# A change to a kernel

A Trainium2 kernel in Tile. Each change is traced through the code before it is run; then its result is given, and at the end why.

## The inputs

From the reference program:

~~~python
kernel_name = 'mk_adaln_ffn_d1_seqx_r4_6cd185'
~~~

The reference program's inputs, by name, type and shape:

~~~text
x: float32 [64, 64, 1024]
itok_B_0_15: int32 [64]
L0_cond_weights: float32 [16, 64, 64]
L0_ffn_qweight: int32 [1024, 768]
L0_ffn_weight_scale: float32 [1024, 1]
L0_ffn_weight_zero_point: float32 [1024, 1]
L0_ffn_bias: float32 [1024]
~~~

## The kernel

This version passes the check below.

~~~python
from contextlib import ExitStack
import concourse.bass as bass
import concourse.tile as tile
from concourse import mybir
from concourse.bass import ds, ts
from concourse._compat import with_exitstack
F32 = mybir.dt.float32
F16 = mybir.dt.float16
BF = mybir.dt.bfloat16
I32 = mybir.dt.int32
U16 = mybir.dt.uint16
AF = mybir.ActivationFunctionType
ALU = mybir.AluOpType
AX = mybir.AxisListType
QUNIT = 2.0**-24
SUMS = 2.0**-13
LARGEST = 4.0
LEAST = 2.0**-100
EXPONENT = 0x7F800000
@with_exitstack
def adaln_ffn(ctx: ExitStack, tc: tile.TileContext, x, cond, cw, qw, ws, wz, bias, out):
    nc = tc.nc
    B, C, T = x.shape
    _, NK, D = cw.shape
    N = qw.shape[2]
    P = 128
    NP = B // 2
    NG = NP // 2
    KT = T // P
    LO, HI = slice(0, C), slice(C, P)
    WARM = 40
    xf = x.rearrange("(i j) c t -> (j c) i t", j=2)
    of = out.rearrange("(i j) c t -> (j c) i t", j=2)
    const = ctx.enter_context(tc.tile_pool(name="const", bufs=1))
    xp = ctx.enter_context(tc.tile_pool(name="xp", bufs=8))
    ap = ctx.enter_context(tc.tile_pool(name="ap", bufs=2))
    hp = ctx.enter_context(tc.tile_pool(name="hp", bufs=2))
    sp = ctx.enter_context(tc.tile_pool(name="sp", bufs=4))
    unpacking = ExitStack()
    qp = unpacking.enter_context(tc.tile_pool(name="qp", bufs=3))
    ps_s = ctx.enter_context(tc.tile_pool(name="ps_s", bufs=2, space=bass.MemoryType.PSUM))
    ps_o = [ctx.enter_context(tc.tile_pool(name="ps_" + n, bufs=1, space=bass.MemoryType.PSUM)) for n in ("h", "a")]
    ctx.enter_context(tc.manual_schedule())
    ctx.enter_context(nc.allow_low_precision("bounds of magnitudes alone"))
    xts = {}
    def load_pair(p, ts_=slice(0, T)):
        g, i = divmod(p, 2)
        if g not in xts:
            xts[g] = xp.tile([P, 2, T], F32, name="xt")
        nc.sync.dma_start(xts[g][:, i, ts_], xf[:, p, ts_])
    def load_x(g):
        xts[g] = xp.tile([P, 2, T], F32, name="xt")
        nc.sync.dma_start(xts[g], xf[:, 2 * g : 2 * g + 2, :])
    qr = qp.tile([P, 4, N], U16, name="qr", bufs=1)
    qv = qw.rearrange("h (w p) n -> p h w n", p=P)
    def load_q(w, n=1):
        nc.sync.dma_start(qr[:, w : w + n, :], qv[:, w // 2, w % 2 : w % 2 + n, :])
    w32 = const.tile([P, NK, D], F32, name="w32")
    cb = const.tile([NK, B], I32, name="cb")
    zsb = const.tile([P, N], F32, name="zsb")
    zsc = const.tile([P, N], F32, name="zsc")
    scb = const.tile([P, N], F32, name="scb")
    bib = const.tile([P, N], F32, name="bib")
    nc.scalar.dma_start(cb, cond.partition_broadcast(NK))
    ahead = const.tile([NK, 2, 16], F32, name="ahead")
    nc.scalar.dma_start(ahead[:, 0, :], x[0:4, 0 : C : C // 4, 0:16].rearrange("b c t -> (b c) t"))
    nc.scalar.dma_start(ahead[:, 1, :].bitcast(U16), qw[0, 0 : 2 * P : P // 8, 0:32])
    nc.sync.dma_start(w32[LO], cw[LO])
    load_pair(0, slice(0, T // 2))
    load_pair(0, slice(T // 2, T))
    load_pair(1)
    load_q(0)
    load_q(1)
    load_q(2, 2)
    load_pair(2)
    nc.sync.dma_start(w32[HI], cw[HI])
    nc.sync.dma_start(zsb, wz.rearrange("n o -> (n o)").partition_broadcast(P))
    load_pair(3)
    nc.sync.dma_start(scb, ws.rearrange("n o -> (n o)").partition_broadcast(P))
    load_x(2)
    load_x(3)
    nc.sync.dma_start(bib, bias.partition_broadcast(P))
    dummy = const.tile([P, P], BF, name="dummy")
    nc.vector.memset(dummy, 1.0)
    one = const.tile([P, 2], F32, name="one")
    nc.vector.memset(one, 0.0)
    nc.scalar.activation(one, one, AF.Copy, bias=1.0)
    wbd = const.tile([P, 2, P], F32, name="wbd")
    nc.gpsimd.memset(wbd, 0.0)
    ones = const.tile([P, P], BF, name="ones")
    nc.gpsimd.memset(ones, 0.0)
    for h in (LO, HI):
        nc.gpsimd.memset(ones[h, h], SUMS)
    all_ones = const.tile([P, P], BF, name="all_ones")
    nc.gpsimd.memset(all_ones, SUMS)
    half = const.tile([P, 2], F32, name="half")
    nc.gpsimd.memset(half, 0.0)
    for j, h in enumerate((LO, HI)):
        nc.gpsimd.memset(half[h, j : j + 1], 1.0)
    spread = const.tile([P, P], BF, name="spread")
    nc.gpsimd.memset(spread, LARGEST)
    kio_i = const.tile([NK, 1], I32, name="kio_i")
    nc.gpsimd.iota(kio_i, pattern=[[0, 1]], base=0, channel_multiplier=1)
    kio = const.tile([NK, 1], F32, name="kio")
    nc.vector.tensor_copy(kio, kio_i)
    off = const.tile([P, P], I32, name="off")
    nc.gpsimd.iota(off, pattern=[[1, P]], base=0, channel_multiplier=-1)
    eye = const.tile([P, P], BF, name="eye")
    nc.vector.tensor_scalar(eye, off, 0, None, ALU.is_equal)
    def powers(sums, up, down, least=True):
        if least:
            nc.vector.tensor_scalar(sums, sums, LEAST, None, ALU.max)
        nc.vector.tensor_scalar(
            down.bitcast(I32), sums.bitcast(I32), EXPONENT, EXPONENT, ALU.bitwise_and, ALU.bitwise_xor
        )
        nc.vector.tensor_scalar(up.bitcast(I32), sums.bitcast(I32), EXPONENT, None, ALU.bitwise_and)
    q16 = const.tile([P, KT, N], U16, name="q16")
    qT = q16.bitcast(F16)
    def unpack(kt, n=1):
        w = kt if kt < 2 else kt - 2 if kt < 6 else kt - 4
        to, of_ = q16[:, kt : kt + n, :], qr[:, w : w + n, :]
        if kt in (2, 3, 6, 7):
            nc.vector.tensor_scalar(to, of_, 6 if kt < 4 else 8, 63, ALU.logical_shift_right, ALU.bitwise_and)
        else:
            nc.vector.tensor_scalar(to, of_, 63, None, ALU.bitwise_and)
    tab = const.tile([P, NK, 2, D], F16, name="tab")
    wupb = const.tile([P, NP], F32, name="wupb")
    wdn = const.tile([P, NK], F32, name="wdn")
    wsc = qp.tile([P, NK, D], F32, name="wsc", bufs=1)
    wmx = const.tile([P, P], BF, name="wmx")
    nc.gpsimd.memset(wmx, 0.0)
    hot = const.tile([P, B], BF, name="hot")
    nc.gpsimd.memset(hot, 0.0)
    tmp = {}
    def weights_largest():
        nc.vector.tensor_reduce(wmx[LO, 0:NK], w32[LO], AX.X, ALU.max, apply_absolute_value=True)
    def weights_turn():
        pt = ps_s.tile([P, C], F32, name="pt", tag="s")
        nc.tensor.matmul(pt, lhsT=wmx, rhs=eye[:, LO], start=True, stop=True)
        tmp["pt"] = pt
    def weights_diagonal():
        most = const.tile([P, 1], F32, name="most")
        nc.vector.tensor_reduce(most, tmp["pt"], AX.X, ALU.max)
        diag = const.tile([P, NK], BF, name="diag")
        nc.vector.tensor_scalar(diag, eye[:, 0:NK], most[:, 0:1], None, ALU.mult)
        tmp["diag"] = diag
    def weights_bounds():
        pw = ps_s.tile([P, NK], F32, name="pw", tag="s")
        nc.tensor.matmul(pw, lhsT=spread, rhs=tmp["diag"], start=True, stop=True)
        tmp["pw"] = pw
    def weights_powers():
        powers(tmp["pw"], tmp["pw"], wdn)
    def weights_scaled():
        nc.gpsimd.tensor_tensor(wsc, w32, wdn.unsqueeze(2).to_broadcast([P, NK, D]), ALU.mult)
    def weights_high():
        nc.scalar.copy(tab[:, :, 0, :], wsc)
    def weights_low():
        nc.vector.tensor_tensor(tab[:, :, 1, :], wsc, tab[:, :, 0, :], ALU.subtract)
    def weights_hot():
        nc.vector.tensor_scalar(hot[0:NK, :], cb, kio[:, 0:1], None, ALU.is_equal)
    def weights_own():
        up_k = tmp["pw"]
        nc.vector.tensor_tensor(up_k, up_k, eye[:, 0:NK], ALU.mult)
        tmp["up_1"] = const.tile([P, 1], F32, name="up_1")
        nc.vector.tensor_reduce(tmp["up_1"], up_k, AX.X, ALU.add)
    def weights_up():
        tmp["up_w"] = const.tile([P, P], BF, name="up_w")
        nc.vector.tensor_scalar(tmp["up_w"], spread, tmp["up_1"][:, 0:1], None, ALU.mult)
    def weights_of_batches():
        pb_ = ps_s.tile([P, B], F32, name="pb_", tag="s")
        nc.tensor.matmul(pb_, lhsT=tmp["up_w"], rhs=hot, start=True, stop=True)
        for j, h in enumerate((LO, HI)):
            nc.vector.tensor_scalar(
                wupb[h], pb_.rearrange("p (i j) -> p i j", j=2)[h, :, j], 1.0 / LARGEST, None, ALU.mult
            )
    wsts = {}
    conditions = {}
    def conditions_of(p, eng=nc.sync):
        conditions[p] = [
            eng.value_load(cb[0:1, 2 * p + j : 2 * p + j + 1], min_val=0, max_val=NK - 1) for j in range(2)
        ]
    def select_pair(p, eng=nc.sync):
        g, i = divmod(p, 2)
        if i == 0:
            wsts[g] = sp.tile([P, 2, 2, 2, D], F16, name="wst")
        if p not in conditions:
            conditions_of(p, eng)
        for j, k in enumerate(conditions[p]):
            to, of_ = wsts[g][:, i, :, j, :], tab[:, ds(k, 1), :, :].rearrange("p o a d -> p (o a) d")
            if eng is nc.sync:
                eng.dma_start(to, of_)
            else:
                eng.tensor_copy(to, of_)
    def select(g):
        for p in (2 * g, 2 * g + 1):
            select_pair(p)
    st = {}
    BOTH = slice(0, 2)
    def magnitudes(g, i):
        if g not in st:
            st[g] = {
                "l1": sp.tile([P, 2], BF, name="l1"),
                "u": sp.tile([P, 2], F32, name="u"),
                "hs": sp.tile([P, 2], F32, name="hs"),
                "xs": sp.tile([P, 2], F32, name="xs"),
                "up": sp.tile([P, 2], F32, name="up"),
                "down": sp.tile([P, 2], F32, name="down"),
                "hf": ap.tile([P, 2, T], F16, name="hf"),
                "lf": ap.tile([P, 2, T], F16, name="lf"),
                "xa": ap.tile([P, 2, 2, T], F16, name="xa"),
            }
        junk = ap.tile([P, T], BF, name="junk", bufs=1)
        nc.scalar.activation(junk, xts[g][:, i, :], AF.Abs, accum_out=st[g]["l1"][:, i : i + 1])
    def bounds(g, sl=BOTH):
        pl = ps_s.tile([P, 2], F32, name="pl", tag="s")
        nc.tensor.matmul(pl[:, sl], lhsT=ones, rhs=st[g]["l1"][:, sl], start=True, stop=True)
        st[g]["pl"] = pl
    def scales(g, sl=BOTH):
        powers(st[g]["pl"][:, sl], st[g]["up"][:, sl], st[g]["down"][:, sl])
    def unscales(g):
        nc.vector.scalar_tensor_tensor(st[g]["u"], st[g]["up"], 0.25 / QUNIT, wupb[:, 2 * g : 2 * g + 2], ALU.mult, ALU.mult)
    def scales_in_full(g):
        pl = st[g]["pl"]
        powers(pl, pl, st[g]["down"])
        nc.vector.scalar_tensor_tensor(st[g]["u"], pl, 0.25 / QUNIT, wupb[:, 2 * g : 2 * g + 2], ALU.mult, ALU.mult)
    ALL = slice(0, T)
    HALVES = [slice(0, T // 2), slice(T // 2, T)]
    def split_1(g, i, ts_=ALL, sums=None):
        nc.scalar.activation(
            st[g]["hf"][:, i, ts_],
            xts[g][:, i, ts_],
            AF.Copy,
            scale=st[g]["down"][:, i : i + 1],
            accum_out=st[g]["xs"][:, i : i + 1] if sums is None else sums,
        )
    def split_2(g, i, ts_=ALL):
        nc.vector.scalar_tensor_tensor(
            st[g]["lf"][:, i, ts_],
            xts[g][:, i, ts_],
            st[g]["down"][:, i : i + 1],
            st[g]["hf"][:, i, ts_],
            ALU.mult,
            ALU.subtract,
        )
    HALVES_OF = ((LO, HI), (HI, LO))
    def stacked_high(g, i):
        s = slice(i, i + 1)
        for j, (h, _) in enumerate(HALVES_OF):
            nc.scalar.activation(
                st[g]["xa"][h, i, j], xts[g][h, i], AF.Copy, scale=st[g]["down"][h, s], accum_out=st[g]["xs"][h, s]
            )
    def stacked_low(g, i, j):
        h, o = HALVES_OF[j]
        xa = st[g]["xa"]
        nc.vector.scalar_tensor_tensor(
            xa[o, i, j], xts[g][h, i], st[g]["down"][h, i : i + 1], xa[h, i, j], ALU.mult, ALU.subtract
        )
    def stack_high(g, sl=BOTH, ts_=ALL):
        hf, xa = st[g]["hf"], st[g]["xa"]
        nc.sync.dma_start(xa[LO, sl, 0, ts_], hf[LO, sl, ts_])
        nc.sync.dma_start(xa[HI, sl, 1, ts_], hf[HI, sl, ts_])
    def stack_low(g, sl=BOTH, ts_=ALL):
        lf, xa = st[g]["lf"], st[g]["xa"]
        nc.sync.dma_start(xa[HI, sl, 0, ts_], lf[LO, sl, ts_])
        nc.sync.dma_start(xa[LO, sl, 1, ts_], lf[HI, sl, ts_])
    def sums_high(g):
        st[g]["xh"] = sp.tile([P, 2, 2], F16, name="xh")
        for j, h in enumerate((LO, HI)):
            nc.scalar.copy(st[g]["xh"][h, :, j], st[g]["xs"][h, :])
    def sums_low(g, eng):
        xs, xh = st[g]["xs"], st[g]["xh"]
        for j, (h, o) in enumerate(((LO, HI), (HI, LO))):
            if eng is not nc.scalar:
                eng.tensor_tensor(xh[o, :, j], xs[h, :], xh[h, :, j], ALU.subtract)
                continue
            for i in range(2):
                s = slice(i, i + 1)
                nc.scalar.activation(xh[o, s, j], xh[h, s, j], AF.Identity, bias=xs[h, s], scale=-1.0)
    def feature_sums(g):
        xh = st[g]["xh"]
        pu = ps_s.tile([P, 2, 2], F32, name="pu", tag="s")
        for i in range(2):
            for a in range(2):
                nc.tensor.matmul(
                    pu[:, i, :],
                    lhsT=wsts[g][:, i, a].rearrange("p j d -> p (j d)"),
                    rhs=xh[:, i, :],
                    start=(a == 0),
                    stop=(a == 1),
                )
        st[g]["pu"] = pu
    def unscale_sums(g):
        for j, h in enumerate((LO, HI)):
            nc.vector.scalar_tensor_tensor(
                st[g]["hs"][h, :], st[g]["pu"][h, :, j], QUNIT, st[g]["u"][h, :], ALU.mult, ALU.mult
            )
    xm = {}
    wm = const.tile([P, 2, 2], F32, name="wm")
    pb = const.tile([P, 2, 3, 2], BF, name="pb")
    st[0] = {n: const.tile([P, 2], F32, name=n + "0") for n in ("xs", "u", "hs")}
    updown = const.tile([P, 2, 2, 2], F32, name="updown")
    def early_select(p, j, eng):
        h = (LO, HI)[j]
        k = eng.value_load(cb[0:1, 2 * p + j : 2 * p + j + 1], min_val=0, max_val=NK - 1)
        to, of_ = wbd[h, p, h], w32[LO, ds(k, 1), :].rearrange("p o d -> p (o d)")
        if eng is nc.scalar:
            eng.copy(to, of_)
        else:
            eng.tensor_copy(to, of_)
    def early_weights(p):
        wl = const.tile([P, 1], F32, name=f"wl{p}")
        nc.vector.tensor_reduce(wl, wbd[:, p, :], AX.X, ALU.max, apply_absolute_value=True)
        nc.vector.tensor_scalar(wm[:, p, :], half, wl[:, 0:1], None, ALU.mult)
    def early_sums(p):
        junk = ap.tile([P, T], BF, name="junk", bufs=1)
        nc.scalar.activation(junk, xts[0][:, p, :], AF.Copy, accum_out=st[0]["xs"][:, p : p + 1])
    def early_magnitudes(p, n, ts_, eng):
        xm[p, n] = const.tile([P, 1], F32, name=f"xm{p}{n}")
        if eng is nc.scalar:
            junk = ap.tile([P, T], BF, name="junk", bufs=1)
            nc.scalar.activation(junk[:, ts_], xts[0][:, p, ts_], AF.Abs, accum_out=xm[p, n])
        else:
            nc.vector.tensor_reduce(xm[p, n], xts[0][:, p, ts_], AX.X, ALU.max, apply_absolute_value=True)
    def early_rows(p, n):
        nc.vector.tensor_scalar(pb[:, p, n, :], wm[:, p, :], xm[p, n][:, 0:1], LEAST, ALU.mult, ALU.max)
    def early_bounds(p, parts):
        pl = ps_s.tile([P, 2], F32, name="pl", tag="s")
        for n in range(parts):
            nc.tensor.matmul(pl, lhsT=all_ones, rhs=pb[:, p, n, :], start=(n == 0), stop=(n == parts - 1))
        tmp["pl"] = pl
    def early_scales(p):
        powers(tmp["pl"], updown[:, p, 0, :], updown[:, p, 1, :], least=False)
    def early_unscales(p):
        for j, h in enumerate((LO, HI)):
            nc.vector.tensor_scalar(st[0]["u"][h, p : p + 1], updown[h, p, 0, j : j + 1], 0.5 / QUNIT, None, ALU.mult)
    def early_stage1(p, ph, kts=range(KT)):
        for kt in kts:
            nc.tensor.matmul(
                ph[:, kt % ph.shape[1], :, :], lhsT=xts[0][:, p, ts(kt, P)], rhs=wbd[:, p, :], start=True, stop=True
            )
    def early_high(p, ph, kts):
        if p not in hs_pair:
            hs_pair[p] = [hp.tile([P, KT, P], F16, name="hh"), hp.tile([P, KT, P], F16, name="hl")]
        for j, h in enumerate((LO, HI)):
            nc.scalar.activation(
                hs_pair[p][0][:, kts, h], ph[:, :, j, :], AF.Copy, scale=updown[:, p, 1, j : j + 1]
            )
    def early_low(p, ph, kts):
        hh, hl = hs_pair[p]
        for j, h in enumerate((LO, HI)):
            nc.vector.scalar_tensor_tensor(
                hl[:, kts, h], ph[:, :, j, :], updown[:, p, 1, j : j + 1], hh[:, kts, h], ALU.mult, ALU.subtract
            )
    def early_feature_sums(p):
        s = slice(p, p + 1)
        pu = ps_s.tile([P, 1], F32, name="pu", tag="s")
        nc.tensor.matmul(pu, lhsT=wbd[:, p, :], rhs=st[0]["xs"][:, s], start=True, stop=True)
        nc.vector.tensor_copy(st[0]["hs"][:, s], pu)
    def early_zero_points(p):
        g, i = divmod(p, 2)
        zt = ap.tile([P, N], F32, name="zt", bufs=3)
        nc.scalar.activation(zt, zsb, AF.Copy, scale=st[g]["hs"][:, i : i + 1])
        tmp["zt", p] = zt
    def early_minus(p):
        g, i = divmod(p, 2)
        nc.vector.scalar_tensor_tensor(
            pos[p], pos[p], st[g]["u"][:, i : i + 1], tmp["zt", p], ALU.mult, ALU.subtract
        )
    def early_res(p):
        tmp["res", p] = late.tile([P, N], F32, name=f"res{p}")
        nc.vector.tensor_tensor(tmp["res", p], pos[p], scb, ALU.mult)
    def early_out(p):
        early_minus(p)
        early_res(p)
    def early_add(p):
        g, i = divmod(p, 2)
        xt = xts[g][:, i, :]
        nc.gpsimd.tensor_tensor(xt, xt, tmp["res", p], ALU.add)
    hs_pair = {}
    def stage1(p):
        g, i = divmod(p, 2)
        ph = ps_o[0].tile([P, KT, 2, D], F32, name="ph")
        for kt in range(KT):
            for j in range(2):
                for a in range(2):
                    nc.tensor.matmul(
                        ph[:, kt, j, :],
                        lhsT=st[g]["xa"][:, i, j, ts(kt, P)],
                        rhs=wsts[g][:, i, a, j, :],
                        start=(a == 0),
                        stop=(a == 1),
                    )
        return ph.rearrange("p k j d -> p k (j d)")
    def stage1_high(p, ph, kts=slice(0, KT)):
        if p not in hs_pair:
            hs_pair[p] = [hp.tile([P, KT, P], F16, name="hh"), hp.tile([P, KT, P], F16, name="hl")]
        nc.scalar.copy(hs_pair[p][0][:, kts, :], ph[:, kts, :])
    def stage1_low(p, ph, kts=slice(0, KT)):
        hh, hl = hs_pair[p]
        nc.vector.tensor_tensor(hl[:, kts, :], ph[:, kts, :], hh[:, kts, :], ALU.subtract)
    pos = {}
    def products(po, p, kts, ks, cols, at):
        for kt in kts:
            for k in ks:
                for c, a in zip(cols, at):
                    nc.tensor.matmul(
                        po[:, a],
                        lhsT=hs_pair[p][k][:, kt, :],
                        rhs=qT[:, kt, c],
                        start=(kt == 0 and k == 0),
                        stop=(kt == KT - 1 and k == 1),
                    )
    BANKS = [slice(0, 512), slice(512, N)]
    def stage2_tiles(p, kts, ks=range(2)):
        if p not in pos:
            pos[p] = ps_o[1 + p % 2].tile([P, N], F32, name="po", tag="po")
        products(pos[p], p, kts, ks, BANKS, BANKS)
    def stage2_bank(p, n, ks=range(2), kts=range(KT)):
        if p not in pos:
            pos[p] = ps_o[1 + p % 2].tile([P, N], F32, name="po", tag="po")
        for k in ks:
            products(pos[p], p, kts, [k], [BANKS[n]], [BANKS[n]])
    def stage2(p):
        for n in range(2):
            stage2_bank(p, n)
    def add_bias(p):
        g, i = divmod(p, 2)
        xt = xts[g][:, i, :]
        nc.gpsimd.tensor_tensor(xt, xt, bib, ALU.add)
    def zero_points(p):
        g, i = divmod(p, 2)
        zt = ap.tile([P, N], F32, name="zt", bufs=3)
        nc.scalar.activation(zt, zsc, AF.Copy, scale=st[g]["hs"][:, i : i + 1])
        xt = xts[g][:, i, :]
        nc.gpsimd.tensor_tensor(xt, xt, zt, ALU.subtract)
    def scale_out(p, cols=slice(0, N), po=None):
        g, i = divmod(p, 2)
        po = pos[p][:, cols] if po is None else po
        nc.vector.scalar_tensor_tensor(po, po, st[g]["u"][:, i : i + 1], scb[:, cols], ALU.mult, ALU.mult)
    def accumulate(p, cols=slice(0, N), po=None):
        g, i = divmod(p, 2)
        po = pos[p][:, cols] if po is None else po
        nc.vector.tensor_tensor(xts[g][:, i, cols], po, xts[g][:, i, cols], ALU.add)
    def store(p, cols=slice(0, N)):
        g, i = divmod(p, 2)
        nc.sync.dma_start(of[:, p, cols], xts[g][:, i, cols])
    pc = ps_s.tile([P, P], F32, name="pc", tag="s")
    FIRST, SECOND = slice(0, 1), slice(1, 2)
    LOWER, UPPER = slice(0, KT // 2), slice(KT // 2, KT)
    for _ in range(WARM):
        nc.tensor.matmul(pc, lhsT=dummy, rhs=dummy, start=True, stop=True)
    early = ExitStack()
    ps_e = early.enter_context(tc.tile_pool(name="ps_e", bufs=2, space=bass.MemoryType.PSUM))
    ph0a, ph0b = [ps_e.tile([P, KT // 2, 2, D], F32, name="ph0") for _ in range(2)]
    ph1 = ps_o[0].tile([P, KT, 2, D], F32, name="ph")
    early_select(0, 0, nc.gpsimd)
    early_select(0, 1, nc.scalar)
    early_select(1, 0, nc.gpsimd)
    early_select(1, 1, nc.gpsimd)
    for n in range(2, 8):
        conditions_of(n, nc.gpsimd)
    weights_largest()
    early_weights(0)
    early_magnitudes(0, 0, slice(0, T // 2), nc.scalar)
    early_stage1(0, ph0a, range(0, 4))
    early_rows(0, 0)
    early_magnitudes(0, 1, slice(T // 2, 3 * T // 4), nc.vector)
    early_magnitudes(0, 2, slice(3 * T // 4, T), nc.scalar)
    early_rows(0, 1)
    early_rows(0, 2)
    early_weights(1)
    early_stage1(0, ph0b, range(4, KT))
    early_bounds(0, 3)
    early_scales(0)
    early_high(0, ph0a, LOWER)
    early_high(0, ph0b, UPPER)
    early_stage1(1, ph1)
    unpack(0)
    unpack(1)
    early_low(0, ph0a, LOWER)
    early_magnitudes(1, 0, ALL, nc.scalar)
    stage2_tiles(0, range(0, 2), [0])
    unpack(2, 2)
    early_low(0, ph0b, UPPER)
    early_rows(1, 0)
    weights_turn()
    weights_diagonal()
    weights_hot()
    unpack(4, 2)
    stage2_tiles(0, range(0, 2), [1])
    unpack(6, 2)
    early_sums(0)
    early_sums(1)
    stage2_tiles(0, range(2, 4))
    weights_bounds()
    early_bounds(1, 1)
    early_scales(1)
    weights_powers()
    weights_scaled()
    weights_own()
    magnitudes(1, 0)
    early_high(1, ph1, slice(0, KT))
    stage2_tiles(0, range(4, 6))
    bounds(1, FIRST)
    scales(1, FIRST)
    early_low(1, ph1, slice(0, KT))
    early.close()
    ps_o.append(ctx.enter_context(tc.tile_pool(name="ps_b", bufs=1, space=bass.MemoryType.PSUM)))
    stacked_high(1, 0)
    for j in range(2):
        stacked_low(1, 0, j)
    weights_high()
    stage2_tiles(0, range(6, KT))
    early_feature_sums(0)
    early_feature_sums(1)
    magnitudes(1, 1)
    early_zero_points(0)
    early_unscales(0)
    weights_up()
    weights_low()
    unpacking.close()
    late = ctx.enter_context(tc.tile_pool(name="late", bufs=1))
    select_pair(2, nc.gpsimd)
    nc.gpsimd.tensor_tensor(zsc, zsb, scb, ALU.mult)
    for n in range(3, 8):
        select_pair(n, nc.gpsimd)
    stage2_tiles(1, range(0, 4), [0])
    stage2_tiles(1, range(0, 4), [1])
    bounds(1, SECOND)
    scales(1, SECOND)
    early_minus(0)
    early_res(0)
    stage2_tiles(1, range(4, 7))
    stacked_high(1, 1)
    stacked_low(1, 1, 0)
    ph = stage1(2)
    stage1_high(2, ph, LOWER)
    stage1_high(2, ph, UPPER)
    early_zero_points(1)
    stage2_tiles(1, range(7, KT))
    magnitudes(2, 0)
    magnitudes(2, 1)
    stage1_low(2, ph)
    stacked_low(1, 1, 1)
    weights_of_batches()
    unscales(1)
    early_unscales(1)
    sums_high(1)
    sums_low(1, nc.gpsimd)
    early_minus(1)
    stage2_bank(2, 0, [0])
    stage2_bank(2, 1, [0])
    ph = stage1(3)
    stage1_high(3, ph)
    bounds(2)
    feature_sums(1)
    scales(2)
    unscales(2)
    unscale_sums(1)
    early_res(1)
    split_1(2, 0)
    stack_high(2, FIRST)
    split_2(2, 0)
    stack_low(2, FIRST)
    split_1(2, 1)
    stack_high(2, SECOND)
    stage1_low(3, ph)
    stage2_bank(2, 0, [1])
    stage2_bank(2, 1, [1])
    split_2(2, 1)
    stack_low(2, SECOND)
    sums_high(2)
    sums_low(2, nc.gpsimd)
    early_zero_points(2)
    magnitudes(3, 0)
    magnitudes(3, 1)
    load_x(4)
    add_bias(5)
    add_bias(4)
    early_zero_points(3)
    LATE = {5 + 2 * n: ((add_bias, early_add)[n % 2], n // 2) for n in range(8)}
    def window(p):
        g, i = divmod(p, 2)
        if p == 3:
            stage2_bank(p, 0)
        if p + 1 < NP:
            ph = stage1(p + 1)
        if i == 1 and g + 2 < NG:
            bounds(g + 2)
        if i == 1 and g + 1 < NG:
            feature_sums(g + 1)
        if p - 1 < 4:
            early_out(p - 1)
        else:
            scale_out(p - 1)
        if i == 1 and g + 2 < NG:
            scales_in_full(g + 2)
        if i == 1 and g + 1 < NG:
            unscale_sums(g + 1)
        if p + 1 < NP:
            stage1_high(p + 1, ph)
        if p - 1 >= 4:
            accumulate(p - 1)
            store(p - 1)
        if p + 1 < NP:
            stage1_low(p + 1, ph)
        if i == 0:
            if g + 3 < NG:
                load_x(g + 3)
            if g + 1 < NG:
                sums_high(g + 1)
                sums_low(g + 1, nc.scalar)
            if g + 2 < NG:
                magnitudes(g + 2, 0)
                magnitudes(g + 2, 1)
            if g + 1 < NG:
                add_bias(p + 2)
                add_bias(p + 3)
            if g + 2 < NG:
                select(g + 2)
        else:
            if g + 2 < NG:
                for n in range(2):
                    split_1(g + 2, n)
                    split_2(g + 2, n)
                for sl in (FIRST, SECOND) if p == 3 else (BOTH,):
                    stack_high(g + 2, sl)
                    stack_low(g + 2, sl)
            if g + 1 < NG:
                zero_points(p + 1)
                zero_points(p + 2)
        if p in LATE:
            what, n = LATE[p]
            what(n)
            if what is early_add:
                store(n)
        if p == 3:
            stage2_bank(p, 1)
        elif p < NP - 1:
            stage2(p)
    for p in range(3, NP):
        window(p)
    p = NP - 1
    for cols, pool, tag in ((slice(0, 512), ps_o[2], "po"), (slice(512, 768), ps_o[0], "ph"), (slice(768, N), ps_o[1], "po")):
        po = pool.tile([P, cols.stop - cols.start], F32, name="pe", tag=tag)
        products(po, p, range(KT), range(2), [cols], [slice(0, cols.stop - cols.start)])
        scale_out(p, cols, po)
        accumulate(p, cols, po)
        store(p, cols)
_FIELDS = 4
def _by_field(a):
    return a.reshape(*a.shape[:-1], -1, _FIELDS).swapaxes(-1, -2).reshape(a.shape)
def _by_feature(a):
    return a.reshape(*a.shape[:-1], _FIELDS, -1).swapaxes(-1, -2).reshape(a.shape)
def _twice(a):
    return a[None].repeat(2, 0).transpose(0, 2, 1, 3).reshape(-1, len(a), a.shape[2])
def _words(a):
    b = a.astype("<i4", copy=False).reshape(len(a), -1, 3).view("u1").reshape(len(a), -1, 12)
    b = b[..., [0, 1, 4, 8, 5, 9, 2, 3, 6, 7, 10, 11]]
    return _by_field(b.copy().view("<u2").transpose(2, 1, 0))
_LAYOUTS = {
    "x": _by_field,
    "itok_B_0_15": lambda a: a,
    "L0_cond_weights": _twice,
    "L0_ffn_qweight": _words,
    "L0_ffn_weight_scale": lambda a: _by_field(a[:, 0])[:, None],
    "L0_ffn_weight_zero_point": lambda a: _by_field(a[:, 0])[:, None],
    "L0_ffn_bias": _by_field,
}
_OUTS = [((64, 64, 1024), "float32")]
def kernel(**inputs):
    import numpy as _np
    import concourse.bacc as _bacc
    import concourse.tile as _tile
    from concourse import mybir as _mybir
    from concourse.bass_utils import run_bass_kernel_spmd as _run
    nc = _bacc.Bacc("TRN2", target_bir_lowering=False, num_devices=1)
    arrays, args = {}, []
    for name, layout in _LAYOUTS.items():
        a = _np.ascontiguousarray(layout(_np.ascontiguousarray(inputs[name])))
        arrays[f"in_{name}_dram"] = a
        args.append(nc.dram_tensor(f"in_{name}_dram", a.shape, _mybir.dt.from_np(a.dtype), kind="ExternalInput").ap())
    for i, (shape, dtype) in enumerate(_OUTS):
        dt = _mybir.dt.from_np(_np.dtype(dtype))
        args.append(nc.dram_tensor(f"out_{i}_dram", shape, dt, kind="ExternalOutput").ap())
    with _tile.TileContext(nc) as tc:
        adaln_ffn(tc, *args)
    r = _run(nc, [arrays], core_ids=[0])
    got = tuple(_np.ascontiguousarray(_by_feature(_np.asarray(r.results[0][f"out_{i}_dram"]))) for i in range(len(_OUTS)))
    return got[0]
~~~

## The check

Each version is built for the chip and then run in the instruction-level simulator with its race detector on. The run must end, and the outputs must be finite and agree with the reference within bounds. A version can fail by a data race, a semaphore race, a deadlock, NaN or inf, wrong values, a read of memory that it has not written, or a refusal by the build. The simulator fills memory that was never written with NaN and refuses most reads of bytes that still belong to an earlier tile. Tile gives a tile its slot at its first write; tiles of one tag take their slots in the order in which the code first writes them, while other ready work may be reordered; a deadlock over slots is found when the kernel is built.

## Change 1, to the kernel above

~~~diff
--- before.py
+++ after.py
@@ -356,22 +356,12 @@
         pu = ps_s.tile([P, 1], F32, name="pu", tag="s")
         nc.tensor.matmul(pu, lhsT=wbd[:, p, :], rhs=st[0]["xs"][:, s], start=True, stop=True)
         nc.vector.tensor_copy(st[0]["hs"][:, s], pu)
-    def early_zero_points(p):
-        g, i = divmod(p, 2)
-        zt = ap.tile([P, N], F32, name="zt", bufs=3)
-        nc.scalar.activation(zt, zsb, AF.Copy, scale=st[g]["hs"][:, i : i + 1])
-        tmp["zt", p] = zt
-    def early_minus(p):
-        g, i = divmod(p, 2)
+    def early_out(p):
+        g, i = divmod(p, 2)
+        tmp["res", p] = late.tile([P, N], F32, name=f"res{p}")
         nc.vector.scalar_tensor_tensor(
-            pos[p], pos[p], st[g]["u"][:, i : i + 1], tmp["zt", p], ALU.mult, ALU.subtract
+            tmp["res", p], pos[p], st[g]["u"][:, i : i + 1], scb, ALU.mult, ALU.mult
         )
-    def early_res(p):
-        tmp["res", p] = late.tile([P, N], F32, name=f"res{p}")
-        nc.vector.tensor_tensor(tmp["res", p], pos[p], scb, ALU.mult)
-    def early_out(p):
-        early_minus(p)
-        early_res(p)
     def early_add(p):
         g, i = divmod(p, 2)
         xt = xts[g][:, i, :]
@@ -489,8 +479,6 @@
     unpack(4, 2)
     stage2_tiles(0, range(0, 2), [1])
     unpack(6, 2)
-    early_sums(0)
-    early_sums(1)
     stage2_tiles(0, range(2, 4))
     weights_bounds()
     early_bounds(1, 1)
@@ -511,10 +499,8 @@
         stacked_low(1, 0, j)
     weights_high()
     stage2_tiles(0, range(6, KT))
-    early_feature_sums(0)
-    early_feature_sums(1)
     magnitudes(1, 1)
-    early_zero_points(0)
+    early_sums(0)
     early_unscales(0)
     weights_up()
     weights_low()
@@ -528,15 +514,14 @@
     stage2_tiles(1, range(0, 4), [1])
     bounds(1, SECOND)
     scales(1, SECOND)
-    early_minus(0)
-    early_res(0)
+    early_out(0)
     stage2_tiles(1, range(4, 7))
     stacked_high(1, 1)
     stacked_low(1, 1, 0)
     ph = stage1(2)
     stage1_high(2, ph, LOWER)
     stage1_high(2, ph, UPPER)
-    early_zero_points(1)
+    early_sums(1)
     stage2_tiles(1, range(7, KT))
     magnitudes(2, 0)
     magnitudes(2, 1)
@@ -547,17 +532,18 @@
     early_unscales(1)
     sums_high(1)
     sums_low(1, nc.gpsimd)
-    early_minus(1)
+    early_out(1)
     stage2_bank(2, 0, [0])
     stage2_bank(2, 1, [0])
     ph = stage1(3)
     stage1_high(3, ph)
     bounds(2)
     feature_sums(1)
+    early_feature_sums(0)
+    early_feature_sums(1)
     scales(2)
     unscales(2)
     unscale_sums(1)
-    early_res(1)
     split_1(2, 0)
     stack_high(2, FIRST)
     split_2(2, 0)
@@ -571,14 +557,12 @@
     stack_low(2, SECOND)
     sums_high(2)
     sums_low(2, nc.gpsimd)
-    early_zero_points(2)
     magnitudes(3, 0)
     magnitudes(3, 1)
     load_x(4)
     add_bias(5)
     add_bias(4)
-    early_zero_points(3)
-    LATE = {5 + 2 * n: ((add_bias, early_add)[n % 2], n // 2) for n in range(8)}
+    LATE = {5 + 4 * n + k: (what, n) for n in range(4) for k, what in enumerate((add_bias, zero_points, early_add))}
     def window(p):
         g, i = divmod(p, 2)
         if p == 3:
~~~

### Trace

1. The diff, in order.
- `early_zero_points`, `early_minus` and `early_res` go. `early_out(p)` becomes one Vector op: PSUM `pos[p]` times `u` times `scb`, into the `late` tile `res{p}`.
- `early_sums(0)` and `early_sums(1)` leave the place after `unpack(6, 2)`. They write `st[0]["xs"]` and the tag `junk`.
- Both `early_feature_sums` leave the place after `stage2_tiles(0, range(6, KT))`; `early_sums(0)` takes the place of `early_zero_points(0)`.
- `early_out(0)` replaces the minus/res pair; `early_sums(1)` replaces `early_zero_points(1)`.
- `early_out(1)` replaces `early_minus(1)`. Both `early_feature_sums` now follow `feature_sums(1)` (PSUM tag `s`, 2 slots). `early_res(1)` goes.
- `early_zero_points(2)` and `(3)` go (tag `zt`, 3 slots; `st[1]["hs"]`).
- `LATE` gets three entries per early pair: `add_bias`, `zero_points`, `early_add`.

2. Algebra. Before: `(po*u - zsb*hs)*scb` was added to x + bias. Now `po*u*scb` is added and `zero_points` subtracts `zsc*hs`, where `zsc = zsb*scb`. The two agree up to rounding. For pairs 0 and 1, `hs` is the raw `pu` from `wbd` and `xs`, with no scale, and it entered unscaled before too. The values are right if the order holds.

3. `early_out` operands. The inputs are one PSUM tensor, one `[P,1]` SBUF scalar and one SBUF tensor `scb`; the output is SBUF float32. Only one tensor input lies in PSUM, which the Trainium skill's PSUM page allows VectorE. `late` is opened after `unpacking.close()`, and the first call, `early_out(0)`, stands below that line. `u` for pair 0 comes from `early_unscales(0)`, above it. For pair 1, `early_unscales(1)` precedes `early_out(1)`. For pairs 2 and 3, `unscales(1)` writes `st[1]["u"]` before windows 3 and 4. Every operand has a writer.

4. `LATE` by hand. n=0 gives windows 5, 6, 7; n=1 gives 9, 10, 11; n=2 gives 13, 14, 15; n=3 gives 17, 18, 19. NP = 64/2 = 32, so windows run from 3 to 31 and all twelve entries are met. `if what is early_add: store(n)` still stores at 7, 11, 15 and 19, as before. `xts[0]` and `xts[1]` therefore live as long as they did, and the `xp` tag of 8 slots sees no longer holding from the stores.

5. Which `hs` do the late calls read? `zero_points(0)` at window 6 and `zero_points(1)` at window 10 read `st[0]["hs"]`, a `const` tile that is never recycled. `zero_points(2)` at window 13 and `zero_points(3)` at window 17 compute `g = 1` and read `st[1]["hs"]`. That tile comes from `"hs": sp.tile([P, 2], F32, name="hs")`, and `sp` has `bufs=4`.

6. Slots of tag `hs`. The first writers are `unscale_sums(g)`. Group 1 writes before the windows. Inside the windows `if i == 1 and g + 1 < NG: unscale_sums(g + 1)` gives:
- window 3 (g=1): group 2;
- window 5: group 3;
- window 7: group 4;
- window 9 (g=4): group 5.

Groups 1 to 4 take the four slots. Group 5 needs a slot back at window 9, and the next in turn is group 1's. Before the change the last reader of `st[1]["hs"]` was `early_zero_points(3)`, ahead of window 3, so the slot was free. Now its readers lie at windows 13 and 17.

7. Could another slot serve group 5? Group 2's `hs` is read by `zero_points(4)` and `zero_points(5)` in window 3 (`zero_points(p + 1)`, `zero_points(p + 2)`), so it may be free by window 9. If the allocator takes any free slot, group 5 takes group 2's and group 1 simply keeps one of the four. Step 6's claim that the slot must be group 1's is thus only one of two readings. A free-pool allocator, which the slots of a tag suggest, would get by with three circulating slots: groups 3 and 4 are read at windows 5 and 7, group 5 at 9. With strict rotation, `unscale_sums(5)` waits for `zero_points(3)` of window 17, whose `zt` is first written after that of `zero_points(10)`, which reads group 5's `hs`: a cycle. The printed lines do not settle which holds.

8. PSUM tag `s` at the moved sums. `ps_s` has `bufs=2`. The order of first writes is: `bounds(2)` writes `pl`, `feature_sums(1)` writes `pu`, `early_feature_sums(0)` writes a second `pu`, `early_feature_sums(1)` a third. The readers are `scales(2)` for `pl` and `unscale_sums(1)` for the first `pu`. Both stand in the code after the two `early_feature_sums`.

9. Slots there. With `pl` in one slot and `pu` of group 1 in the other, both are live. The matmul of `early_feature_sums(0)` needs one of them released: by `scales(2)`, or by `unscale_sums(1)`. Right behind this matmul in the code comes `nc.vector.tensor_copy(st[0]["hs"][:, s], pu)`, and only then, also on Vector, `powers(...)` of `scales(2)`.

10. Is this a cycle? In code order on Vector, the copy waits for the matmul, the matmul waits for the slot of `pl`, and that slot waits for `scales(2)`, which stands behind the copy. VectorE is strict FIFO. The kernel runs under `ctx.enter_context(tc.manual_schedule())`, whose name says that the written order is kept. In that case nothing breaks the ring. Both free-slot and rotating allocation fail alike, since both slots are held. Were ready work moved ahead, `scales(2)` depends only on `bounds(2)` and could go first, and this ring would open.

11. Did the old code have such a shape? There `early_feature_sums(0)` came after `scales(1, FIRST)` had consumed its `pl`. The live tile of tag `s` was `pw`, read until `weights_own()`, which is also earlier. Each sum was copied out before the next needed its slot. After `bounds(2)` and `feature_sums(1)` the old code wrote no tile of tag `s` before `scales(2)` and `unscale_sums(1)`. In the windows the pattern is again at most two tiles, `bounds` and `feature_sums`, then their readers. The new place is the only one with three or more.

12. Remaining places. `early_sums(0)` and `(1)` both precede the feature sums that read `xs`. `junk` has one slot, with Scalar as its only writer and no reader. `zt` has 3 slots; each is consumed by the subtract on GpSimd in the same call. `zsc` is written before every `zero_points`. In `early_add` the x tile already holds bias and zero point in GpSimd order with tracked dependencies. No race appears.

13. Weighing. The values are right, and every operand is legal and written. The first fault met is the PSUM tag `s` ring before window 3: two live tiles whose readers stand behind a third tile's copy on the same engine. A second risk is `st[1]["hs"]`, held to window 17 over a 4-slot tag. Both end in the same class, a cycle over slots found at the build. The forecast is a deadlock; the chance of a pass rests on a scheduler that moves `scales(2)` forward and an allocator that picks any free slot.

Verdict before the run: it deadlocks (chance of passing: 7 in 100).

### Result

The version deadlocked.

~~~text
DeadlockException: Deadlock detected!
Tile pu_694 (needed by I-695, InstMatmult from kernel.py::357) is waiting for a slot of tag 's' of pool 'ps_s' (bufs=2); all of that tag's slots are held by pl_687, pu_689.
If the tiles on a line above must be live at the same time, raise bufs= for their tag or give some of them another tag.
  line 670, in kernel: with _tile.TileContext(nc) as tc:
~~~

## Trying a fix

Steps 8 to 10 found this fault. The message's `pu_694` is the tile of `early_feature_sums(0)`; `pl_687` comes from `bounds(2)` and `pu_689` from `feature_sums(1)`. These two fill `bufs=2`, so both must be read before either early sum is formed.

~~~diff
--- before.py
+++ after.py
@@ -540,9 +540,9 @@
     bounds(2)
     feature_sums(1)
-    early_feature_sums(0)
-    early_feature_sums(1)
     scales(2)
     unscales(2)
     unscale_sums(1)
+    early_feature_sums(0)
+    early_feature_sums(1)
     split_1(2, 0)
     stack_high(2, FIRST)
~~~

`scales(2)` and `unscale_sums(1)` now read both held tiles before a third is needed, and each early sum is copied out directly. Both `hs` columns are still ready before window 6. The remaining risk is `st[1]["hs"]`, held until window 17: group 5 needs a slot at window 9. The message speaks of slots being held, which suggests a free pool; groups 2 to 4 have been read by then, so a pass is likely. Chance of passing: 88 in 100.

The patched version passed the check.

The run confirms the cure: the patched version passes the check, though it was not run on a chip. "both must be read before either early sum is formed" is false: one freed slot serves both sums in turn. "held until window 17" is wrong: `zero_points(3)` runs in window 18. The change's aim stays whole.

## Why change 1 failed

The rule that decides the case is printed in the message: a new tile waits while all slots of its tag are held. A slot comes back only after its tile's last access, which for these two held tiles is a read. Before the change the early sums stood ahead of `bounds(2)`, after `scales(1, FIRST)` and `weights_own()` had read the earlier tiles of tag `s`, so a slot was free. After it, both slots are held by tiles whose readers, `scales(2)` and `unscale_sums(1)`, stand on Vector behind the copy out of the third tile, so neither slot can come back.

On a chip. The build stops while the instructions are being ordered, so no program exists and nothing reaches a chip.

The trace in hindsight. The trace's forecast was right, and steps 8 to 10 decided it.

Step 5 is false: "`zero_points(2)` at window 13 and `zero_points(3)` at window 17". With `5 + 4 * n + k` and k=1 they fall in windows 14 and 18. Step 6 repeats it ("readers lie at windows 13 and 17"), as do step 7 ("of window 17") and step 13 ("held to window 17").

Step 10 took the kept order from the name `manual_schedule`, a guess that the result supports. Step 7's doubt over the four `hs` slots is settled for this kernel: the patched version keeps the same `LATE` readers and builds, which strict rotation would not allow by step 7's own ring, so group 5 gets a freed slot of another group. Step 6's "the next in turn is group 1's" is therefore false, and so is step 13's "Both end in the same class", since the `hs` tag makes no cycle.

To carry over. When a change moves the first write of a tile, in PSUM or in SBUF, count the tiles of its tag already written whose last access is still to be issued at the new place, and compare with `bufs`. If the count reaches `bufs`, the new tile must wait, and the build deadlocks when none of the held tiles can have its last access before something that itself waits for the new tile.
